# A change to a kernel

A Trainium2 kernel in raw Bass. Each change is traced through the code before it is run; then its result is given, and at the end why.

## The inputs

From the reference program:

~~~python
kernel_name = 'mk_gnn_preln_d1_gnn_r8_5683ff'
_drawn_inputs = setup_inputs
def setup_inputs(seed: int=0):
    np.random.seed(seed)
    _w = jnp.asarray
    def _rec_inputs():
        import jax
        import jax.numpy as jnp
        _gk = jax.random.key(seed)
        x = -8.776e-05 + 1 * jax.random.normal(jax.random.fold_in(_gk, 1), (1250, 512), jnp.float32)
        src = jax.random.randint(jax.random.fold_in(_gk, 2), (40000,), 0, 1250, jnp.int32)
        dst = jnp.minimum((1250 * jax.random.uniform(jax.random.fold_in(_gk, 3), (40000,)) ** 2.0).astype(jnp.int32), 9999)
        _o = jnp.argsort(dst, stable=True)
        src = src[_o]
        dst = dst[_o]
        return (x, src, dst)
    x, src, dst = _rec_inputs()
    def _L0_gnn_setup():
        import jax, jax.numpy as jnp
        import numpy as np
        N_NODES = 1250
        N_EDGES = 20000
        D_FEAT = 512
        OUT_CH = 512
        key = jax.random.key(seed)
        k1, k2, k3, k4 = jax.random.split(key, 4)
        x = jax.random.normal(k1, (N_NODES, D_FEAT), dtype=jnp.float32)
        edge_index = jax.random.randint(k2, (N_EDGES, 2), 0, N_NODES, dtype=jnp.int64)
        W = jax.random.normal(k3, (OUT_CH, 2 * D_FEAT), dtype=jnp.float32) / np.sqrt(2 * D_FEAT)
        b = jax.random.normal(k4, (OUT_CH,), dtype=jnp.float32) * 0.01
        return {'x': x, 'edge_index': edge_index, 'num_local_nodes': N_NODES, 'W': W, 'b': b}
    _L0_gnn_all = _L0_gnn_setup()
    _L0_gnn_in = {k: v for k, v in _L0_gnn_all.items() if k in ('W', 'b')}
    del _L0_gnn_all
    return {'x': x, 'src': src, 'dst': dst, 'L0_gnn_W': _L0_gnn_in['W'], 'L0_gnn_b': _L0_gnn_in['b']}
def setup_inputs(seed=0):
    import zlib
    import numpy as np
    out = dict(_drawn_inputs(seed))
    spreads = {}
    factors = {'L0_gnn_b': 4.142}
    for name, (base, spread) in spreads.items():
        noise = np.random.default_rng([zlib.crc32(name.encode()), seed]).standard_normal(out[name].shape)
        drawn = base * np.exp(spread * noise) if base else spread * noise
        out[name] = jnp.asarray(drawn.astype(out[name].dtype))
    for name, factor in factors.items():
        out[name] = (out[name] * factor).astype(out[name].dtype)
    return out
~~~

## The kernel

This version passes the check below. Lines that stand in the diff are not repeated here, as marked.

~~~python
from contextlib import ExitStack
import concourse.bass as bass
from concourse import mybir
ALU = mybir.AluOpType
ACT = mybir.ActivationFunctionType
F32 = mybir.dt.float32
F16 = mybir.dt.float16
BF16 = mybir.dt.bfloat16
I32 = mybir.dt.int32
P = 128
EPS = 1e-5
GROUP = 2
def bass_gnn_edge_messages(nc, x, src, dst, wt, bias, out):
    N, D = x.shape
    (E,) = src.shape
    KC = D // P
    NB = -(-N // P)
    LAST = N - (NB - 1) * P
    EP = max(p for p in range(1, P + 1) if E % p == 0)
    EC = E // EP
    GS = GROUP * P
# ... lines 22 to 33 stand in the diff
        def sem(name):
            return ctx.enter_context(nc.semaphore(name))
        bank = [ctx.enter_context(nc.psum_tensor(f"bank{i}", [P, 512], F32)) for i in range(8)]
        acc = sb("acc", [P, NB, D], F32)
        w_sb = sb("w_sb", [P, 2 * KC, D], F32)
        b_sb = sb("b_sb", [P, D], F32)
        iota1 = sb("iota1", [P, P], F32)
        iota16 = sb("iota16", [P, NT], F16)
        pcol = sb("pcol", [P, 1], F32)
# ... lines 43 to 49 stand in the diff
        tmp_i = sb("tmp_i", [EP, EC], I32)
# ... lines 51 to 64 stand in the diff
        ngr = sb("ngr", [P, NB], F32)
# ... lines 66 to 72 stand in the diff
        std = sb("std", [P, NB], F32)
        rstd = sb("rstd", [P, NB], F32)
        nmr = sb("nmr", [P, NB], F32)
        h = sb("h", [P, 2, D], F32)
        hT = sb("hT", [P, 2, D], F32)
        v_out = sb("v_out", [P, 2, D], F32)
# ... lines 79 to 147 stand in the diff
            sp.dma_start(out[(NB - 1) * P:N, :], acc[0:LAST, NB - 1, :]).then_inc(out_stored, 16)
            sp.wait_ge(out_stored, 32)
        @block.gpsimd
        def _(pool):
            nc.gpsimd.memset(acc[:, NB - 1, :], 0.0).then_inc(rest_zero, 1)
            nc.gpsimd.iota(iota1[:], pattern=[[1, P]], base=1, channel_multiplier=0,
                           allow_small_or_imprecise_dtypes=True).then_inc(consts, 1)
            nc.gpsimd.iota(pcol[:], pattern=[[1, 1]], base=1, channel_multiplier=1,
                           allow_small_or_imprecise_dtypes=True).then_inc(consts, 1)
            nc.gpsimd.iota(iota16[:], pattern=[[1, NT]], base=0, channel_multiplier=0,
# ... lines 158 to 163 stand in the diff
                                        ALU.subtract).then_inc(u_rest, 1)
# ... lines 165 to 182 stand in the diff
            def link(ins):
# ... lines 184 to 198 stand in the diff
                last = nc.vector.tensor_scalar(in_blk[:, b, :], blk_f[:], float(b), None, ALU.is_equal,
# ... lines 200 to 217 stand in the diff
            link(nc.vector.tensor_scalar(ngr_i[:], tot_i[:], GS.bit_length() - 1, None, ALU.arith_shift_right))
            link(nc.vector.tensor_copy(ngr[:], ngr_i[:]))
            link(nc.vector.tensor_tensor_scan(g_end[:], ones[:, 0:NB], ngr[:], 0.0, ALU.mult, ALU.add))
            link(nc.vector.tensor_tensor(g_start[:], g_end[:], ngr[:], ALU.subtract))
            link(nc.vector.tensor_scalar(off[:], g_start[:], float(GS), -1.0, ALU.mult, ALU.add))
            link(nc.vector.tensor_tensor(off[0:EP, :], off[0:EP, :], ps_cnt[0:EP, 0:NB], ALU.add))
            for b in range(NB):
# ... lines 225 to 230 stand in the diff
            link(nc.vector.tensor_copy(pos_i[:], pos[:]))
            nc.vector.tensor_scalar(pos_hi_i[:], pos_i[:], 7, None, ALU.arith_shift_right)
# ... lines 233 to 417 stand in the diff
    from concourse.bass_utils import run_bass_kernel_spmd
    nc = bacc.Bacc("TRN2", target_bir_lowering=False, num_devices=1)
    laid = {
        "x": np.ascontiguousarray(inputs["x"]),
        "src": np.ascontiguousarray(inputs["src"]),
        "dst": np.ascontiguousarray(inputs["dst"]),
        "wt": np.ascontiguousarray(np.asarray(inputs["L0_gnn_W"]).T),
        "bias": np.ascontiguousarray(inputs["L0_gnn_b"]),
    }
    args = {k: nc.dram_tensor(f"in_{k}", a.shape, mybir.dt.from_np(a.dtype), kind="ExternalInput").ap()
            for k, a in laid.items()}
    out = nc.dram_tensor("out_0", laid["x"].shape, F32, kind="ExternalOutput").ap()
    bass_gnn_edge_messages(nc, args["x"], args["src"], args["dst"], args["wt"], args["bias"], out)
    r = run_bass_kernel_spmd(nc, [{f"in_{k}": a for k, a in laid.items()}], core_ids=[0])
    return r.results[0]["out_0"]
~~~

## The check

Each version is built for the chip and then run in the instruction-level simulator with its race detector on. The run must end, and the outputs must be finite and agree with the reference within bounds. A version can fail by a data race, a semaphore race, a deadlock, NaN or inf, wrong values, a read of memory that it has not written, or a refusal by the build. The simulator fills memory that was never written with NaN and refuses most reads of bytes that still belong to an earlier tile.

## Change 1, to the kernel above

~~~diff
--- before.py
+++ after.py
@@ -22,12 +22,21 @@
     NG = (E + NB * (GS - 1)) // GS
     NT = NG * GROUP
     assert NT <= 512 and EC % NB == 0 and D == 512
-    PR = 8
-    CPB = EC // NB
+    B = 8
+    BATCHES = EC // B
+    EARLY = 2
+    PAIRS = (NB - EARLY) // 2
+    BPT = BATCHES // PAIRS
+    FIRST = BPT // 4 * 2
     R = 8
-    R4 = 4
+    FROM_DRAM = (3, 7)
+    SPREAD = [j for j in range(R) if j not in FROM_DRAM]
+    RA = len(SPREAD)
+    M4, U3 = 4, 3
     TURNS = NT // R
+    assert (NB - EARLY) % 2 == 0 and BATCHES % PAIRS == 0 and BPT % 2 == 0 and RA % (2 * U3) == 0
     v_rows = nc.dram_tensor("v_rows", [N, D], F32, kind="Internal").ap()
+    u_rows = nc.dram_tensor("u_rows", [N, D], F32, kind="Internal").ap()
     with ExitStack() as ctx:
         def sb(name, shape, dt):
             return ctx.enter_context(nc.sbuf_tensor(name, shape, dt))
@@ -43,7 +52,9 @@
         ident = sb("ident", [P, P], F32)
         earlier = sb("earlier", [P, P], F32)
         ones = sb("ones", [P, 512], F32)
-        group_no = sb("group_no", [1, NG], F32)
+        zeros = sb("zeros", [EP, P], F16)
+        iota_b = sb("iota_b", [P, P, B], F16)
+        group_no = sb("group_no", [P, NG], F32)
         eps_col = sb("eps_col", [P, 1], F32)
         src_i = sb("src_i", [EP, EC], I32)
         dst_i = sb("dst_i", [EP, EC], I32)
@@ -51,14 +62,14 @@
         blk_i = sb("blk_i", [EP, EC], I32)
         blk_f = sb("blk_f", [EP, EC], F32)
         node1 = sb("node1", [EP, EC], F32)
-        dst_f = sb("dst_f", [EP, EC], F32)
+        dst_h = sb("dst_h", [EP, EC], F16)
         in_blk = sb("in_blk", [EP, NB, EC], F32)
         cnt = sb("cnt", [EP, NB], F32)
         running = sb("running", [EP, NB, EC], F32)
         pos = sb("pos", [EP, EC], F32)
         pos_i = sb("pos_i", [EP, EC], I32)
         pos_hi_i = sb("pos_hi_i", [EP, EC], I32)
-        pos_lo = sb("pos_lo", [EP, EC], F32)
+        pos_lo = sb("pos_lo", [EP, EC], F16)
         pos_hi = sb("pos_hi", [EP, EC], F32)
         tot_i = sb("tot_i", [P, NB], I32)
         ngr_i = sb("ngr_i", [P, NB], I32)
@@ -66,7 +77,7 @@
         g_end = sb("g_end", [P, NB], F32)
         g_start = sb("g_start", [P, NB], F32)
         off = sb("off", [P, NB], F32)
-        gb_f = sb("gb_f", [1, NG], F32)
+        gb_f = sb("gb_f", [P, NG], F32)
         gb_i = sb("gb_i", [1, NG], I32)
         stats = sb("stats", [P, NB, 6], F32)
         mv = sb("mv", [P, NB, 2], F32)
@@ -79,69 +90,104 @@
         u_f = sb("u_f", [P, 2, D], F32)
         u_r = sb("u_r", [P, 2, D], F32)
         u3 = sb("u3", [P, 3, NB, D], BF16)
-        hot_lo_d = sb("hot_lo_d", [EP, PR, P], F16)
-        hot_lo_s = sb("hot_lo_s", [EP, PR, P], F16)
-        hot_hi = sb("hot_hi", [EP, PR, NT], F16)
+        hot_lo = sb("hot_lo", [EP, 2, P, B], F16)
+        hot_lo_d = sb("hot_lo_d", [EP, 2, P, B], F16)
+        hot_lo_s = sb("hot_lo_s", [EP, 2, B, P], F16)
+        hot_hi = sb("hot_hi", [EP, 2, B, NT], F16)
         slot_dst = sb("slot_dst", [P, NT + R], I32)
+        slot_src = sb("slot_src", [P, NT + R], I32)
         slot_node1 = sb("slot_node1", [P, NT], F32)
+        node0 = sb("node0", [P, NT], F32)
         window = sb("window", [P, R], I32)
+        window_u = sb("window_u", [P, len(FROM_DRAM)], I32)
         v_t = sb("v_t", [P, R, D], F32)
         hot = sb("hot", [P, R, P], F32)
-        hotT = sb("hotT", [P, R4, P], BF16)
-        pre = sb("pre", [P, R4, D], F32)
-        msg = sb("msg", [P, R4, D], F32)
+        hotT = sb("hotT", [P, U3, P], BF16)
+        pre = sb("pre", [P, RA, D], F32)
+        msg = sb("msg", [P, M4, D], F32)
         place_d, place_s = bank[0], bank[1]
         ps_hT, ps_u, ps_v, ps_cnt = bank[2], bank[3], bank[4], bank[5]
-        ps_exp = [bank[i] for i in (0, 1, 2, 3)]
+        ps_spread = [bank[i] for i in (0, 1, 2)]
         ps_hotT = [bank[i] for i in (4, 5)]
         ps_agg = [bank[i] for i in (6, 7)]
-        src_in, dst_in, x_in, w_in, b_in = (sem(n) for n in ("src_in", "dst_in", "x_in", "w_in", "b_in"))
+        src_in, dst_in, w_in, b_in = (sem(n) for n in ("src_in", "dst_in", "w_in", "b_in"))
+        x_in = [sem(f"x_in{i}") for i in range(2)]
         rest_zero = sem("rest_zero")
         consts = sem("consts")
         masks = sem("masks")
         dve_step = sem("dve_step")
-        counted = sem("counted")
-        summed = sem("summed")
+        counted, summed = sem("counted"), sem("summed")
         mv_ready, std_ready, norm_ready = sem("mv_ready"), sem("std_ready"), sem("norm_ready")
         h_ready, hT_done, hT_ready = sem("h_ready"), sem("hT_done"), sem("hT_ready")
         u_done, v_done = sem("u_done"), sem("v_done")
         u_biased, u_hi, u_rest, u_mid, u_low = (sem(n) for n in ("u_biased", "u_hi", "u_rest", "u_mid", "u_low"))
         v_copied = sem("v_copied")
         v_stored = [sem(f"v_stored{i}") for i in range(2)]
-        operands, placed = sem("operands"), sem("placed")
-        tables, nodes_ready = sem("tables"), sem("nodes_ready")
+        u_stored = [sem(f"u_stored{i}") for i in range(2)]
+        room = sem("room")
+        lo_ready, operands_d, operands_s = sem("lo_ready"), sem("operands_d"), sem("operands_s")
+        tables, nodes_ready, src_table = sem("tables"), sem("nodes_ready"), sem("src_table")
         groups_ready = sem("groups_ready")
         window_ready = sem("window_ready")
         v_landed = [sem(f"v_landed{i}") for i in range(R)]
+        uv_landed = [sem(f"uv_landed{i}") for i in range(len(FROM_DRAM))]
         hot_ready, hotT_done, hotT_ready = sem("hot_ready"), sem("hotT_done"), sem("hotT_ready")
         spread, pre_ready, msg_ready = sem("spread"), sem("pre_ready"), sem("msg_ready")
         slot_free = sem("slot_free")
         gathers_let = sem("gathers_let")
         summed_tiles, added = sem("summed_tiles"), sem("added")
         out_stored = sem("out_stored")
-        def turns(eng, body, first, last_rest):
+        def tile(i, j):
+            return i * R + j
+        def nth_spread(i, j):
+            return (i + j // R) * RA + SPREAD.index(j % R)
+        def is_spread(j):
+            return j % R in SPREAD
+        def exists(i, j):
+            return not isinstance(i, int) or 0 <= tile(i, j) < NT
+        def at_least(i, j, n):
+            return not isinstance(i, int) or tile(i, j) >= n
+        def turns(eng, step, steps):
             for j in range(R):
-                body(j, j, 0)
+                step(0, j)
             with eng.Fori(1, TURNS) as i:
                 for j in range(R):
-                    body(i * R + j, j, i)
-            for k in range(TURNS * R, last_rest):
-                body(k, k % R, k // R)
+                    step(i, j)
+            for k in range(TURNS * R, steps):
+                step(k // R, k % R)
+        def is_block(g):
+            return not isinstance(g, int) or g < NB
+        def prepare_turns(eng, block_work, batch, ahead=False):
+            def turn(o):
+                for par in range(2):
+                    own = range(FIRST) if par == 0 else range(FIRST, BPT)
+                    if ahead:
+                        block_work(o * 2 + EARLY + par, par, o)
+                    for m in own:
+                        batch(o * BPT + m, m % 2)
+                        if m == own[1] and not ahead:
+                            block_work(o * 2 + EARLY + par, par, o)
+            with eng.Fori(0, PAIRS - 1) as o:
+                turn(o)
+            turn(PAIRS - 1)
         block = ctx.enter_context(nc.Block())
         @block.sync
         def _(sp):
+            sp.dma_start(acc[:, 0:EARLY, :], x[0:EARLY * P, :].rearrange("(b p) d -> p b d", p=P)).then_inc(x_in[0], 16)
             sp.dma_start(src_i[:], src.rearrange("(p c) -> p c", p=EP)).then_inc(src_in, 16)
+            sp.dma_start(w_sb[:], wt.rearrange("(c p) o -> p c o", p=P)).then_inc(w_in, 16)
+            sp.dma_start(acc[:, EARLY:NB - 1, :],
+                         x[EARLY * P:(NB - 1) * P, :].rearrange("(b p) d -> p b d", p=P)).then_inc(x_in[1], 16)
+            sp.wait_ge(rest_zero, 1)
+            sp.dma_start(acc[0:LAST, NB - 1, :], x[(NB - 1) * P:N, :]).then_inc(x_in[1], 16)
             sp.dma_start(dst_i[:], dst.rearrange("(p c) -> p c", p=EP)).then_inc(dst_in, 16)
-            sp.dma_start(acc[:, 0:NB - 1, :],
-                         x[0:(NB - 1) * P, :].rearrange("(b p) d -> p b d", p=P)).then_inc(x_in, 16)
-            sp.wait_ge(rest_zero, 1)
-            sp.dma_start(acc[0:LAST, NB - 1, :], x[(NB - 1) * P:N, :]).then_inc(x_in, 16)
-            sp.dma_start(w_sb[:], wt.rearrange("(c p) o -> p c o", p=P)).then_inc(w_in, 16)
             sp.dma_start(b_sb[:], bias.rearrange("(a d) -> a d", a=1).to_broadcast([P, D])).then_inc(b_in, 16)
             for g in range(NB):
                 rows = P if g < NB - 1 else LAST
                 sp.wait_ge(v_copied, g + 1)
                 sp.dma_start(v_rows[g * P:g * P + rows, :], v_out[0:rows, g % 2, :]).then_inc(v_stored[g % 2], 16)
+                sp.wait_ge(u_biased, g + 1)
+                sp.dma_start(u_rows[g * P:g * P + rows, :], u_f[0:rows, g % 2, :]).then_inc(u_stored[g % 2], 16)
             sp.wait_ge(added, NG)
             sp.dma_start(out[0:(NB - 1) * P, :].rearrange("(b p) d -> p b d", p=P),
                          acc[:, 0:NB - 1, :]).then_inc(out_stored, 16)
@@ -158,6 +204,9 @@
                            allow_small_or_imprecise_dtypes=True).then_inc(consts, 1)
             nc.gpsimd.iota(group_no[:], pattern=[[1, NG]], base=0, channel_multiplier=0,
                            allow_small_or_imprecise_dtypes=True).then_inc(consts, 1)
+            nc.gpsimd.iota(iota_b[:], pattern=[[1, P], [0, B]], base=0, channel_multiplier=0,
+                           allow_small_or_imprecise_dtypes=True).then_inc(consts, 1)
+            nc.gpsimd.memset(zeros[:], 0.0).then_inc(consts, 1)
             for g in range(NB):
                 pool.wait_ge(u_hi, g + 1)
                 nc.gpsimd.tensor_tensor(u_r[:, g % 2, :], u_f[:, g % 2, :], u3[:, 0, g, :],
@@ -165,18 +214,32 @@
                 pool.wait_ge(u_mid, g + 1)
                 nc.gpsimd.tensor_tensor(u3[:, 2, g, :], u_r[:, g % 2, :], u3[:, 1, g, :],
                                         ALU.subtract).then_inc(u_low, 1)
-            pool.wait_ge(v_stored[0], 16 * -(-NB // 2))
-            pool.wait_ge(v_stored[1], 16 * (NB // 2))
+            for par in range(2):
+                pool.wait_ge(v_stored[par], 16 * ((NB + 1 - par) // 2))
+                pool.wait_ge(u_stored[par], 16 * ((NB + 1 - par) // 2))
             pool.wait_ge(window_ready, 1)
-            def gather(t, j, i):
-                if not (isinstance(t, int) and t < R):
-                    pool.wait_ge(slot_free, t - R + 1)
+            def step(i, j):
+                if exists(i, j):
+                    if at_least(i, j, R):
+                        pool.wait_ge(slot_free, tile(i, j) - R + 1)
+                        pool.sem_inc(gathers_let, 1)
+                    nc.gpsimd.indirect_dma_start(
+                        out=v_t[:, j, :], out_offset=None, in_=v_rows,
+                        in_offset=bass.IndirectOffsetOnAxis(ap=window[:, j:j + 1], axis=0),
+                    ).then_inc(v_landed[j], 16)
+                if not is_spread(j - 3) and exists(i, j - 3) and at_least(i, j - 3, 0):
+                    jj = (j - 3) % R
+                    n = FROM_DRAM.index(jj)
+                    if not at_least(i, j - 3, R):
+                        pool.wait_ge(window_ready, 2)
+                    pool.wait_ge(v_landed[jj], 16 * (i + (j - 3) // R + 1))
                     pool.sem_inc(gathers_let, 1)
-                nc.gpsimd.indirect_dma_start(
-                    out=v_t[:, j, :], out_offset=None, in_=v_rows,
-                    in_offset=bass.IndirectOffsetOnAxis(ap=window[:, j:j + 1], axis=0),
-                ).then_inc(v_landed[j], 16)
-            turns(pool, gather, 0, NT)
+                    nc.gpsimd.indirect_dma_start(
+                        out=v_t[:, jj, :], out_offset=None, in_=u_rows,
+                        in_offset=bass.IndirectOffsetOnAxis(ap=window_u[:, n:n + 1], axis=0),
+                        compute_op=ALU.add,
+                    ).then_inc(uv_landed[n], 16)
+            turns(pool, step, NT + 3)
         @block.vector
         def _(dve):
             chain = [0]
@@ -184,15 +247,34 @@
                 chain[0] += 1
                 ins.then_inc(dve_step, 1)
                 dve.wait_ge(dve_step, chain[0])
+            def statistics(first, last, part):
+                dve.wait_ge(x_in[part], 16 if part == 0 else 32)
+                for b in range(first, last):
+                    rows = P if b < NB - 1 else LAST
+                    ins = nc.vector.bn_stats(stats[0:rows, b, :], acc[0:rows, b, :])
+                link(ins)
+                for b in range(first, last):
+                    rows = P if b < NB - 1 else LAST
+                    ins = nc.vector.bn_aggr(mv[0:rows, b, :], stats[0:rows, b, :])
+                ins.then_inc(mv_ready, 1)
+            def norms(first, last, part):
+                dve.wait_ge(std_ready, part + 1)
+                link(nc.vector.reciprocal(rstd[:, first:last], std[:, first:last]))
+                nc.vector.scalar_tensor_tensor(nmr[:, first:last], mv[:, first:last, 0], -1.0, rstd[:, first:last],
+                                               ALU.mult, ALU.mult).then_inc(norm_ready, 1)
             nc.vector.memset(ones[:], 1.0)
             nc.vector.memset(eps_col[:], EPS)
+            nc.vector.memset(mv[:, NB - 1, :], 0.0)
             nc.vector.memset(slot_dst[:, NT:NT + R], 0)
-            dve.wait_ge(consts, 4)
+            nc.vector.memset(slot_src[:, NT:NT + R], 0)
+            dve.wait_ge(consts, 5)
             nc.vector.tensor_scalar(ident[:], iota1[:], pcol[:], None, ALU.is_equal)
             nc.vector.tensor_scalar(earlier[:], iota1[:], pcol[:], None, ALU.is_gt).then_inc(masks, 1)
+            statistics(0, EARLY, 0)
             dve.wait_ge(src_in, 16)
             nc.vector.tensor_scalar(blk_i[:], src_i[:], 7, None, ALU.arith_shift_right)
             link(nc.vector.tensor_scalar(tmp_i[:], src_i[:], P - 1, None, ALU.bitwise_and))
+            norms(0, EARLY, 0)
             nc.vector.tensor_scalar(node1[:], tmp_i[:], 1.0, None, ALU.add)
             link(nc.vector.tensor_copy(blk_f[:], blk_i[:]))
             for b in range(NB):
@@ -200,18 +282,14 @@
                                                ALU.add, accum_out=cnt[:, b:b + 1])
             last.then_inc(counted, 1)
             dve.wait_ge(dst_in, 16)
-            nc.vector.tensor_copy(dst_f[:], dst_i[:])
-            dve.wait_ge(x_in, 32)
-            for b in range(NB):
-                rows = P if b < NB - 1 else LAST
-                last = nc.vector.bn_stats(stats[0:rows, b, :], acc[0:rows, b, :])
-            link(last)
-            nc.vector.memset(mv[:, NB - 1, :], 0.0)
-            link(nc.vector.bn_aggr(mv[:, 0, :], stats[:, 0, :]))
-            for b in range(1, NB):
-                rows = P if b < NB - 1 else LAST
-                last = nc.vector.bn_aggr(mv[0:rows, b, :], stats[0:rows, b, :])
-            last.then_inc(mv_ready, 1)
+            nc.vector.tensor_copy(dst_h[:], dst_i[:])
+            dve.wait_ge(b_in, 16)
+            def bias_u(g, par, o):
+                dve.wait_ge(u_done, g + 1)
+                if o is not None:
+                    dve.wait_ge(u_low, g - 1)
+                    dve.wait_ge(u_stored[par], 16 * (o + 1))
+                nc.vector.tensor_tensor(u_f[:, par, :], ps_u[:], b_sb[:], ALU.add).then_inc(u_biased, 1)
             dve.wait_ge(counted, 1)
             dve.wait_ge(summed, 1)
             link(nc.vector.tensor_scalar(tot_i[:], ps_cnt[:, 16:16 + NB], float(GS - 1), None, ALU.add))
@@ -225,6 +303,7 @@
                 last = nc.vector.tensor_tensor_scan(running[:, b, :], ones[0:EP, 0:EC], in_blk[:, b, :],
                                                     off[0:EP, b:b + 1], ALU.mult, ALU.add)
             link(last)
+            bias_u(0, 0, None)
             link(nc.vector.tensor_tensor(running[:], running[:], in_blk[:], ALU.mult))
             link(nc.vector.tensor_reduce(pos[:], running[:].rearrange("p b c -> p c b"),
                                          mybir.AxisListType.X, ALU.add))
@@ -233,185 +312,225 @@
             link(nc.vector.tensor_scalar(tmp_i[:], pos_i[:], P - 1, None, ALU.bitwise_and))
             nc.vector.tensor_copy(pos_hi[:], pos_hi_i[:])
             link(nc.vector.tensor_copy(pos_lo[:], tmp_i[:]))
-            link(nc.vector.tensor_scalar(gb_f[:], group_no[:], g_end[0:1, 0:1], None, ALU.is_ge))
+            bias_u(1, 1, None)
+            statistics(EARLY, NB, 1)
+            link(nc.vector.tensor_scalar(gb_f[:], group_no[:], g_end[:, 0:1], None, ALU.is_ge))
             for b in range(1, NB - 1):
-                link(nc.vector.scalar_tensor_tensor(gb_f[:], group_no[:], g_end[0:1, b:b + 1], gb_f[:],
+                link(nc.vector.scalar_tensor_tensor(gb_f[:], group_no[:], g_end[:, b:b + 1], gb_f[:],
                                                     ALU.is_ge, ALU.add))
-            nc.vector.tensor_copy(gb_i[:], gb_f[:]).then_inc(groups_ready, 1)
-            dve.wait_ge(std_ready, 1)
-            link(nc.vector.reciprocal(rstd[:], std[:]))
-            nc.vector.scalar_tensor_tensor(nmr[:], mv[:, :, 0], -1.0, rstd[:], ALU.mult,
-                                           ALU.mult).then_inc(norm_ready, 1)
-            def place(c, j, g):
-                if not (isinstance(c, int) and c < PR):
-                    dve.wait_ge(placed, c - PR + 1)
-                cc = bass.ds(c, 1)
-                nc.vector.tensor_scalar(hot_hi[:, j % PR, :], iota16[0:EP, :], pos_hi[:, cc], None, ALU.is_equal)
-                nc.vector.tensor_scalar(hot_lo_d[:, j % PR, :], iota16[0:EP, 0:P], pos_lo[:, cc], dst_f[:, cc],
-                                        ALU.is_equal, ALU.mult)
-                nc.vector.tensor_scalar(hot_lo_s[:, j % PR, :], iota16[0:EP, 0:P], pos_lo[:, cc], node1[:, cc],
-                                        ALU.is_equal, ALU.mult).then_inc(operands, 1)
-            dve.wait_ge(b_in, 16)
-            def prepare(g, par, first):
-                for j in range(CPB):
-                    place(g * CPB + j, j, g)
-                    if j == CPB - 1:
-                        dve.wait_ge(u_done, g + 1)
-                        if not first:
-                            dve.wait_ge(u_low, g - 1)
-                        nc.vector.tensor_tensor(u_f[:, par, :], ps_u[:], b_sb[:], ALU.add).then_inc(u_biased, 1)
-            prepare(0, 0, True)
-            prepare(1, 1, True)
-            with dve.Fori(1, NB // 2) as g2:
-                prepare(g2 * 2, 0, False)
-                prepare(g2 * 2 + 1, 1, False)
-            dve.wait_ge(placed, EC)
+            nc.vector.tensor_copy(gb_i[:], gb_f[0:1, :]).then_inc(groups_ready, 1)
+            norms(EARLY, NB, 1)
+            def batch(m, par):
+                dve.wait_ge(room, m + 1)
+                cols = bass.ds(m * B, B)
+                def over_slots(t):
+                    return t[:, cols].rearrange("p (a c) -> p a c", a=1).to_broadcast([EP, P, B])
+                nc.vector.tensor_tensor(hot_lo[:, par], iota_b[0:EP], over_slots(pos_lo),
+                                        ALU.is_equal).then_inc(lo_ready, 1)
+                for c in range(B):
+                    nc.vector.tensor_scalar(hot_hi[:, par, c, :], iota16[0:EP, :], pos_hi[:, bass.ds(m * B + c, 1)],
+                                            None, ALU.is_equal)
+                dve.wait_ge(lo_ready, m + 1)
+                nc.vector.tensor_tensor(hot_lo_d[:, par], hot_lo[:, par], over_slots(dst_h),
+                                        ALU.mult).then_inc(operands_d, 1)
+            prepare_turns(dve, bias_u, batch)
+            dve.wait_ge(room, BATCHES + 2)
             nc.vector.tensor_copy(slot_dst[:, 0:NT], place_d[:, 0:NT]).then_inc(tables, 1)
             nc.vector.tensor_copy(slot_node1[:], place_s[:, 0:NT]).then_inc(nodes_ready, 1)
             dve.wait_ge(nodes_ready, 1)
-            def one_hot(t, j):
-                if not (isinstance(t, int) and t < R):
-                    dve.wait_ge(summed_tiles, t - R + 1)
-                nc.vector.tensor_scalar(hot[:, j % R, :], iota1[:], slot_node1[:, bass.ds(t, 1)], None,
+            link(nc.vector.tensor_scalar(node0[:], slot_node1[:], -1.0, 0.0, ALU.add, ALU.max))
+            nc.vector.scalar_tensor_tensor(
+                slot_src[:, 0:NT].rearrange("p (g t) -> p g t", t=GROUP),
+                gb_f[:].rearrange("p (g a) -> p g a", a=1).to_broadcast([P, NG, GROUP]), float(P),
+                node0[:].rearrange("p (g t) -> p g t", t=GROUP), ALU.mult, ALU.add).then_inc(src_table, 1)
+            def one_hot(i, j):
+                if at_least(i, j, R):
+                    dve.wait_ge(summed_tiles, tile(i, j) - R + 1)
+                nc.vector.tensor_scalar(hot[:, j % R, :], iota1[:], slot_node1[:, bass.ds(tile(i, j), 1)], None,
                                         ALU.is_equal).then_inc(hot_ready, 1)
-            one_hot(0, 0)
-            one_hot(1, 1)
-            def step(k, j, i):
-                static = isinstance(k, int)
-                if not static or k + 2 < NT:
-                    one_hot(k + 2, j + 2)
-                if not static or k < NT:
+            for j in range(3):
+                one_hot(0, j)
+            def step(i, j):
+                if is_spread(j) and exists(i, j):
+                    n = SPREAD.index(j)
                     dve.wait_ge(v_landed[j], 16 * (i + 1))
-                    dve.wait_ge(spread, k + 1)
-                    if not (static and k < R4):
-                        dve.wait_ge(msg_ready, k - R4 + 1)
-                    nc.vector.tensor_tensor(pre[:, j % R4, :], v_t[:, j, :], ps_exp[j % R4][:],
+                    dve.wait_ge(spread, nth_spread(i, j) + 1)
+                    nc.vector.tensor_tensor(pre[:, n, :], v_t[:, j, :], ps_spread[n % U3][:],
                                             ALU.add).then_inc(pre_ready, 1)
-                if j % 2 == 0 and not (static and k < 4):
-                    s = k // 2 - 2 if static else i * (R // 2) + (j // 2 - 2)
-                    dve.wait_ge(summed_tiles, 2 * s + 2)
-                    if not (static and s == 0):
+                if exists(i, j + 3):
+                    one_hot(i, j + 3)
+                if j % GROUP == 0 and at_least(i, j, 2 * GROUP):
+                    s = i * (R // GROUP) + (j // GROUP - 2)
+                    dve.wait_ge(summed_tiles, s * GROUP + GROUP)
+                    if at_least(i, j, 2 * GROUP + 1):
                         dve.wait_ge(added, s)
                     b = dve.value_load(gb_i[0:1, bass.ds(s, 1)], min_val=0, max_val=NB - 1)
                     a = acc[:, bass.ds(b, 1), :].rearrange("p a d -> p (a d)")
-                    nc.vector.tensor_tensor(a, a, ps_agg[(j // 2) % 2][:], ALU.add).then_inc(added, 1)
-            turns(dve, step, 0, NT + 3)
+                    nc.vector.tensor_tensor(a, a, ps_agg[(j // GROUP) % 2][:], ALU.add).then_inc(added, 1)
+            turns(dve, step, NT + 3)
         @block.scalar
         def _(act):
-            act.wait_ge(mv_ready, 1)
-            nc.scalar.activation(std[:], mv[:, :, 1], ACT.Sqrt, bias=eps_col[:]).then_inc(std_ready, 1)
-            act.wait_ge(norm_ready, 1)
             def normalize(g, par):
                 nc.scalar.activation(h[:, par, :], acc[:, bass.ds(g, 1), :].rearrange("p a d -> p (a d)"),
                                      ACT.Relu, bias=nmr[:, bass.ds(g, 1)],
                                      scale=rstd[:, bass.ds(g, 1)]).then_inc(h_ready, 1)
-            for g in range(NB):
-                par = g % 2
-                if g >= 2:
-                    act.wait_ge(hT_done, g - 1)
-                normalize(g, par)
+            def turned_h(g, par):
                 act.wait_ge(hT_done, g + 1)
-                if g >= 2:
-                    act.wait_ge(v_done, g - 1)
                 nc.scalar.copy(hT[:, par, :], ps_hT[:]).then_inc(hT_ready, 1)
+            def parts(g, par, o):
                 act.wait_ge(v_done, g + 1)
-                if g >= 2:
-                    act.wait_ge(v_stored[par], 16 * (g // 2))
+                if o is not None:
+                    act.wait_ge(v_stored[par], 16 * (o + 1))
                 nc.scalar.copy(v_out[:, par, :], ps_v[:]).then_inc(v_copied, 1)
                 act.wait_ge(u_biased, g + 1)
-                nc.scalar.copy(u3[:, 0, g, :], u_f[:, par, :]).then_inc(u_hi, 1)
+                nc.scalar.copy(u3[:, 0, bass.ds(g, 1), :].rearrange("p a d -> p (a d)"),
+                               u_f[:, par, :]).then_inc(u_hi, 1)
                 act.wait_ge(u_rest, g + 1)
-                nc.scalar.copy(u3[:, 1, g, :], u_r[:, par, :]).then_inc(u_mid, 1)
+                nc.scalar.copy(u3[:, 1, bass.ds(g, 1), :].rearrange("p a d -> p (a d)"),
+                               u_r[:, par, :]).then_inc(u_mid, 1)
+            act.wait_ge(mv_ready, 1)
+            nc.scalar.activation(std[:, 0:EARLY], mv[:, 0:EARLY, 1], ACT.Sqrt, bias=eps_col[:]).then_inc(std_ready, 1)
+            act.wait_ge(norm_ready, 1)
+            for g in range(EARLY):
+                normalize(g, g)
+            turned_h(0, 0)
+            turned_h(1, 1)
+            parts(0, 0, None)
+            act.wait_ge(mv_ready, 2)
+            nc.scalar.activation(std[:, EARLY:NB], mv[:, EARLY:NB, 1], ACT.Sqrt,
+                                 bias=eps_col[:]).then_inc(std_ready, 1)
+            parts(1, 1, None)
+            act.wait_ge(norm_ready, 2)
+            normalize(2, 0)
+            turned_h(2, 0)
+            normalize(3, 1)
+            def block_work(g, par, o):
+                parts(g, par, o)
+                if is_block(g + 1):
+                    turned_h(g + 1, 1 - par)
+                if is_block(g + 2):
+                    normalize(g + 2, par)
+            def batch(m, par):
+                act.wait_ge(lo_ready, m + 1)
+                for c in range(B):
+                    ins = nc.scalar.activation(hot_lo_s[:, par, c, :], hot_lo[:, par, :, c], ACT.Copy,
+                                               scale=node1[:, bass.ds(m * B + c, 1)])
+                ins.then_inc(operands_s, 1)
+            prepare_turns(act, block_work, batch)
             act.wait_ge(tables, 1)
             nc.scalar.copy(window[:], slot_dst[:, 0:R]).then_inc(window_ready, 1)
-            def turned(t, j):
-                act.wait_ge(hotT_done, t + 1)
-                if not (isinstance(t, int) and t < R4):
-                    act.wait_ge(spread, t - R4 + 1)
-                nc.scalar.copy(hotT[:, j % R4, :], ps_hotT[j % 2][:, 0:P]).then_inc(hotT_ready, 1)
+            act.wait_ge(src_table, 1)
+            for n, j in enumerate(FROM_DRAM):
+                ins = nc.scalar.copy(window_u[:, n:n + 1], slot_src[:, j:j + 1])
+            ins.then_inc(window_ready, 1)
+            def turned(i, j):
+                n = SPREAD.index(j % R)
+                act.wait_ge(hotT_done, nth_spread(i, j) + 1)
+                nc.scalar.copy(hotT[:, n % U3, :], ps_hotT[n % 2][:, 0:P]).then_inc(hotT_ready, 1)
             turned(0, 0)
-            def step(k, j, i):
-                static = isinstance(k, int)
-                if not static or k + 1 < NT:
-                    turned(k + 1, j + 1)
-                act.wait_ge(pre_ready, k + 1)
-                if not (static and k < R4):
-                    act.wait_ge(summed_tiles, k - R4 + 1)
-                nc.scalar.activation(msg[:, j % R4, :], pre[:, j % R4, :], ACT.Relu).then_inc(msg_ready, 1)
-                nc.scalar.copy(window[:, j:j + 1], slot_dst[:, bass.ds(k + R, 1)]).then_inc(slot_free, 1)
-            turns(act, step, 0, NT)
+            def step(i, j):
+                if is_spread(j + 1) and exists(i, j + 1):
+                    turned(i, j + 1)
+                if is_spread(j):
+                    act.wait_ge(pre_ready, nth_spread(i, j) + 1)
+                    taken = pre[:, SPREAD.index(j), :]
+                else:
+                    act.wait_ge(uv_landed[FROM_DRAM.index(j)], 16 * (i + 1))
+                    taken = v_t[:, j, :]
+                if at_least(i, j, M4):
+                    act.wait_ge(summed_tiles, tile(i, j) - M4 + 1)
+                nc.scalar.activation(msg[:, j % M4, :], taken, ACT.Relu).then_inc(msg_ready, 1)
+                if not is_spread(j):
+                    n = FROM_DRAM.index(j)
+                    nc.scalar.copy(window_u[:, n:n + 1], slot_src[:, bass.ds(tile(i, j) + R, 1)])
+                nc.scalar.copy(window[:, j:j + 1], slot_dst[:, bass.ds(tile(i, j) + R, 1)]).then_inc(slot_free, 1)
+            turns(act, step, NT)
         @block.tensor
         def _(pe):
-            pe.wait_ge(masks, 1)
-            pe.wait_ge(counted, 1)
-            nc.tensor.matmul(ps_cnt[0:EP, 0:NB], earlier[0:EP, 0:EP], cnt[:], start=True, stop=True)
-            nc.tensor.matmul(ps_cnt[:, 16:16 + NB], ones[0:EP, 0:P], cnt[:], start=True, stop=True).then_inc(summed, 1)
-            pe.wait_ge(w_in, 16)
-            def place(c, j, start, stop):
-                pe.wait_ge(operands, c + 1)
-                nc.tensor.matmul(place_d[:, 0:NT], hot_lo_d[:, j % PR, :], hot_hi[:, j % PR, :],
-                                 start=start, stop=stop)
-                nc.tensor.matmul(place_s[:, 0:NT], hot_lo_s[:, j % PR, :], hot_hi[:, j % PR, :],
-                                 start=start, stop=stop).then_inc(placed, 1)
-            for g in range(NB):
-                par = g % 2
+            def turn_h(g, par):
                 pe.wait_ge(h_ready, g + 1)
-                if g >= 1:
-                    pe.wait_ge(hT_ready, g)
                 for c in range(KC):
                     last = nc.tensor.transpose(ps_hT[:, c * P:(c + 1) * P], h[:, par, c * P:(c + 1) * P], ident[:])
                 last.then_inc(hT_done, 1)
-                for j in range(CPB // 2):
-                    place(g * CPB + j, j, g == 0 and j == 0, False)
+            def product(g, par, o):
                 pe.wait_ge(hT_ready, g + 1)
-                if g >= 1:
+                if not (isinstance(g, int) and g == 0):
                     pe.wait_ge(u_biased, g)
-                    pe.wait_ge(v_copied, g)
                 for c in range(KC):
                     last = nc.tensor.matmul(ps_u[:], hT[:, par, c * P:(c + 1) * P], w_sb[:, c, :],
                                             start=(c == 0), stop=(c == KC - 1))
                 last.then_inc(u_done, 1)
+                if not (isinstance(g, int) and g == 0):
+                    pe.wait_ge(v_copied, g)
                 for c in range(KC):
                     last = nc.tensor.matmul(ps_v[:], hT[:, par, c * P:(c + 1) * P], w_sb[:, KC + c, :],
                                             start=(c == 0), stop=(c == KC - 1))
                 last.then_inc(v_done, 1)
-                for j in range(CPB // 2, CPB):
-                    place(g * CPB + j, j, False, g == NB - 1 and j == CPB - 1)
+            pe.sem_inc(room, 2)
+            pe.wait_ge(masks, 1)
+            turn_h(0, 0)
+            pe.wait_ge(hT_ready, 1)
+            turn_h(1, 1)
+            pe.wait_ge(w_in, 16)
+            product(0, 0, None)
+            pe.wait_ge(counted, 1)
+            nc.tensor.matmul(ps_cnt[0:EP, 0:NB], earlier[0:EP, 0:EP], cnt[:], start=True, stop=True)
+            nc.tensor.matmul(ps_cnt[:, 16:16 + NB], ones[0:EP, 0:P], cnt[:], start=True, stop=True).then_inc(summed, 1)
+            product(1, 1, None)
+            turn_h(2, 0)
+            pe.wait_ge(consts, 6)
+            for table in (place_d, place_s):
+                nc.tensor.matmul(table[:, 0:NT], zeros[:], iota16[0:EP, :], start=True, stop=False,
+                                 skip_group_check=True)
+            def block_work(g, par, o):
+                product(g, par, o)
+                if is_block(g + 1):
+                    turn_h(g + 1, 1 - par)
+            def batch(m, par):
+                pe.wait_ge(operands_d, m + 1)
+                pe.wait_ge(operands_s, m + 1)
+                for c in range(B):
+                    end = isinstance(m, int) and m == BATCHES - 1 and c == B - 1
+                    nc.tensor.matmul(place_d[:, 0:NT], hot_lo_d[:, par, :, c], hot_hi[:, par, c, :],
+                                     start=False, stop=end, skip_group_check=True)
+                    last = nc.tensor.matmul(place_s[:, 0:NT], hot_lo_s[:, par, c, :], hot_hi[:, par, c, :],
+                                            start=False, stop=end, skip_group_check=True)
+                last.then_inc(room, 1)
+            prepare_turns(pe, block_work, batch, ahead=True)
             pe.wait_ge(nodes_ready, 1)
             pe.wait_ge(groups_ready, 1)
             pe.wait_ge(u_low, NB)
-            def turn(t, j):
-                pe.wait_ge(hot_ready, t + 1)
-                if not (isinstance(t, int) and t < 2):
-                    pe.wait_ge(hotT_ready, t - 1)
-                nc.tensor.transpose(ps_hotT[j % 2][:, 0:P], hot[:, j % R, :], ident[:]).then_inc(hotT_done, 1)
-            turn(0, 0)
-            cur = [None]
-            def step(k, j, i):
-                static = isinstance(k, int)
-                if not static or k + 1 < NT:
-                    turn(k + 1, j + 1)
-                if not static or k < NT:
-                    pe.wait_ge(hotT_ready, k + 1)
-                    if not (static and k < R4):
-                        pe.wait_ge(pre_ready, k - R4 + 1)
-                    if j % 2 == 0:
-                        s = k // 2 if static else i * (R // 2) + j // 2
-                        cur[0] = pe.value_load(gb_i[0:1, bass.ds(s, 1)], min_val=0, max_val=NB - 1)
-                    for part in range(3):
-                        last = nc.tensor.matmul(ps_exp[j % R4][:], hotT[:, j % R4, :],
-                                                u3[:, part, bass.ds(cur[0], 1), :].rearrange("p a d -> p (a d)"),
-                                                start=(part == 0), stop=(part == 2))
-                    last.then_inc(spread, 1)
-                if not (static and k < 2):
-                    t, jj = k - 2, (j - 2) % R
-                    pe.wait_ge(msg_ready, t + 1)
-                    if jj % 2 == 0 and not (static and t < 4):
-                        s = t // 2 if static else i * (R // 2) + (j // 2 - 1)
-                        pe.wait_ge(added, s - 1)
-                    nc.tensor.matmul(ps_agg[(jj // 2) % 2][:], hot[:, jj, :], msg[:, jj % R4, :],
-                                     start=(jj % 2 == 0), stop=(jj % 2 == 1)).then_inc(summed_tiles, 1)
-            turns(pe, step, 0, NT + 2)
+            group_block = [None]
+            def turn_hot(i, j):
+                n = SPREAD.index(j % R)
+                pe.wait_ge(hot_ready, tile(i, j) + 1)
+                nc.tensor.transpose(ps_hotT[n % 2][:, 0:P], hot[:, j % R, :], ident[:]).then_inc(hotT_done, 1)
+            turn_hot(0, 0)
+            turn_hot(0, 1)
+            def step(i, j):
+                if exists(i, j):
+                    if j % GROUP == 0:
+                        group_block[0] = pe.value_load(gb_i[0:1, bass.ds(i * (R // GROUP) + j // GROUP, 1)],
+                                                       min_val=0, max_val=NB - 1)
+                    if is_spread(j):
+                        n = SPREAD.index(j)
+                        pe.wait_ge(hotT_ready, nth_spread(i, j) + 1)
+                        for part in range(3):
+                            last = nc.tensor.matmul(
+                                ps_spread[n % U3][:], hotT[:, n % U3, :],
+                                u3[:, part, bass.ds(group_block[0], 1), :].rearrange("p a d -> p (a d)"),
+                                start=(part == 0), stop=(part == 2))
+                        last.then_inc(spread, 1)
+                if is_spread(j + 2) and exists(i, j + 2):
+                    turn_hot(i, j + 2)
+                if at_least(i, j, 2):
+                    t = (j - 2) % R
+                    if t % GROUP == 0 and not exists(i, j + 2):
+                        pe.wait_ge(added, (tile(i, j) - 2) // GROUP - 1)
+                    pe.wait_ge(msg_ready, tile(i, j) - 1)
+                    nc.tensor.matmul(ps_agg[(t // GROUP) % 2][:], hot[:, t, :], msg[:, t % M4, :],
+                                     start=(t % GROUP == 0), stop=(t % GROUP == GROUP - 1)).then_inc(summed_tiles, 1)
+            turns(pe, step, NT + 2)
 def kernel(**inputs):
     import numpy as np
     import concourse.bacc as bacc
~~~

### Trace

1. Hunks in order.
- Constants: with N=1250, E=40000: NB=10, LAST=98, EP=125, EC=320, NG=166, NT=332. New: B=8, BATCHES=40, PAIRS=4, BPT=10, FIRST=4, SPREAD=[0,1,2,4,5,6], RA=6, U3=3, M4=4; TURNS=41 as before; DRAM `u_rows`.
- Buffers: `zeros`, `iota_b`, wider `group_no`/`gb_f`, fp16 `dst_h`/`pos_lo`, batched `hot_*`, `slot_src`, `node0`, `window_u`, resized `pre`, `msg`, `hotT`.
- Banks: `ps_spread` on 0-2, `ps_hotT` 4-5, `ps_agg` 6-7. Semaphores: `x_in[2]`, `u_stored`, `room`, `lo_ready`, `operands_d/s`, `src_table`, `uv_landed`.
- SP reorders loads and stores `u_rows`; Pool adds two constants and an accumulating gather; DVE, ACT and PE bodies are rewritten.

2. Asserts: 8%2=0, 40%4=0, 10%2=0, 6%6=0, NT=332≤512, 320%10=0. All hold.

3. SBUF bytes per partition. `acc`, `w_sb`, `b_sb` 38912; `iota1`, `iota16`, `pcol`, `ident`, `earlier`, `ones`, `zeros`, `iota_b`, `group_no`, `eps_col` 7224 (46136). Six EPxEC 32-bit buffers 7680, `dst_h` 640, `in_blk` and `running` 25600, `cnt` 40, `pos`, `pos_i`, `pos_hi_i`, `pos_hi` 5120, `pos_lo` 640 (85856). Small tables, `gb_*`, `stats`, `mv` about 1970 (87826). `h`, `hT`, `v_out`, `u_f`, `u_r` 20480; `u3` 30720; `hot_lo*` 12288; `hot_hi` 10624; slot tables 5376; `v_t` 16384; `hot` 4096; `hotT` 768; `pre` 12288; `msg` 8192; windows 40. Total about 209,080. The Trainium skill's SBUF page gives about 208 KiB usable, 212,992. It fits by roughly 3.9 KB.

4. Constants and values. `consts` reaches 6: four old iotas, `iota_b`, `zeros`. DVE waits 5, PE waits 6 before the zero matmuls. fp16 holds dst ≤1249, pos_lo ≤127 and iota16 ≤331 exactly. `zeros` times finite iota gives 0 over all 332 columns with `start=True`, so later `start=False` matmuls add onto written elements. `stop` falls at m=3*10+9=39, an int.

5. Start-up order. DVE `statistics(0, 2, 0)` gives mv_ready 1, ACT std_ready 1, DVE norm_ready 1. ACT normalizes 0 and 1; PE turns 0, waits `hT_ready` 1, turns 1, runs product 0, then counts. Can PE product(1) and DVE block each other? It needs u_biased 1, which DVE gives after `summed`, already issued by PE. Its V half needs v_copied 1 from ACT `parts(0, 0, None)`, whose u_rest comes from Pool. DVE `bias_u(1)` needs only u_done 2. Then mv_ready 2, std_ready 2, norm_ready 2 follow in turn; ACT `parts(1)` needs u_biased 2, already given. No cycle.
`mv[:, NB - 1, :]` is zeroed before aggregation, so partitions 98-127 read by Sqrt are written.

6. Batches. `room` starts at 2; DVE batch m waits m+1: batch 2 waits 3, PE batch 0 done. That completion follows operands_s and operands_d, so `hot_lo`, `hot_lo_d`, `hot_lo_s`, `hot_hi` of that parity are free. ACT writes only after `lo_ready` m+1, hence after room. The parity of o*10+m is m%2. The closing wait 42 equals 2+40.

7. Blocks inside batches, g=2: PE product(2) needs hT_ready 3, u_biased 2, v_copied 2; turn_h(3) needs h_ready 4 from `normalize(3, 1)`. DVE and ACT do batches 0 and 1 without waiting for PE's matmuls, then bias_u(2) waits u_done 3, u_low 1, u_stored[0] 16; ACT parts(2) gives v_copied 3, turned_h(3), normalize(4). PE product(3), before batch 4, then finds all of these. Middle g=5 (o=1, par=1): `u_stored[1]` ≥32 covers blocks 1 and 3. Last g=9: `is_block(10)` stops the extra turn. u_f and v_out reuse is guarded by the stores, so two stores never fly on one parity's semaphore together.

8. New tables. `node0` is linked; `slot_src` is gb*128+node0. Could an empty slot leave the DRAM rows? node0 is clamped to 0 and gb ≤9, giving at most 1152 for an empty slot, within 1250. The tail columns are zeroed. Pool waits 80 on each parity of both stores before gathering.

9. Accumulating gathers. At j=6 tile 3 waits window_ready 2 and `v_landed[3]` 16; at i=1, j=2 tile 7 waits 16*(1-1+1)=16. Middle i=20, j=6: tile 163, count 21. Tail j=6, i=41: tile 331 waits 16*42, and slot 3 has 42 tiles. The full wait precedes the accumulate, as the DMA page asks. It is issued from GpSimd, as that page requires. `window_u` for t+8 precedes the `slot_free` increment on ACT, which the plain gather t+8 awaited.

10. PE spread bank reuse: where is the wait for the DVE read of three spreads back? It lies four tiles back (tile 8 after tile 4). Step 7 waited `msg_ready` 6, so tile 4's pre is finished. `pre` itself is protected by v_landed, whose gather awaited slot_free of the tile eight back. `hotT` reuse: turned(t+1) replaces tile t-3, whose pre_ready ACT already awaited. `ps_hotT`: turn_hot(9) at step 7 replaces tile 6, awaited at step 6.

11. `ps_agg` reuse seems unguarded in the loop, since `added` is awaited only if `not exists(i, j + 2)`. At even tile T, group (T-2)/2 needs DVE's add from step T-2. `turn_hot(i, j + 2)` waits hot_ready T+3, issued by DVE at step T-1, after that add in FIFO order; T+2 is even and always a spread slot. Tail: T=330 waits added 163, T=332 waits 164, as needed.

12. Is `hot` of DRAM tile 331 ready before its aggregation at step 333? The last turn_hot waited only 331. Step 332's added ≥164 comes from DVE step 330, after one_hot(331) at step 328. Closed. Final adds: step 334 gives s=165 with summed 332; `added` reaches 166 and SP stores.

13. Phase change. Banks 0-1 wait `nodes_ready`; bank 2's last read is hT_ready 10; bank 4's last `ps_v` read precedes u_low 10; bank 5's count reads precede `hot_ready`.

14. New operands: the ACT Copy takes a [125,1] fp32 scale, which the ScalarE page allows; stationary step 8 is inside the weight-load range. Broadcast views are two-input DVE streams starting at partition 0. The remaining doubt is builder acceptance of these views and `skip_group_check`. The riskiest access is the `ps_agg` overwrite, closed by `pe.wait_ge(hot_ready, tile(i, j) + 1)`. The forecast is a pass.

Verdict before the run: it passes the check (chance of passing: 77 in 100).

### Result

The version passed the check.

## Why change 1 passed

A near version failed with a data race:

~~~text
PsumBankConflict: PSUM bank conflict (core 0): PE WRITE(bank6) and the earlier DVE READ(bank6) both use PSUM bank 6, partitions 0-31, and nothing orders them: the earlier instruction is DVE instruction #1236 and engine PE is only synchronized with DVE instructions through #1234.
Prior Instruction I-1583 : DVE TensorTensor out=[dt.float32@acc_set:R[DVE_tmp_1588][[5120, 128], [1, 512]]] in=[dt.float32@acc_set:R[DVE_tmp_1588][[5120, 128], [1, 512]], dt.float32@bank6_set:[[512, 128], [1, 512]]] op=AluOpType.add  update:S[added]++1
[cut]
~~~

From that version to this one:

~~~diff
--- before.py
+++ after.py
@@ -526,4 +526,6 @@
                 if at_least(i, j, 2):
                     t = (j - 2) % R
+                    if t % GROUP == 0 and not exists(i, j + 2):
+                        pe.wait_ge(added, (tile(i, j) - 2) // GROUP - 1)
                     pe.wait_ge(msg_ready, tile(i, j) - 1)
                     nc.tensor.matmul(ps_agg[(t // GROUP) % 2][:], hot[:, t, :], msg[:, t % M4, :],
~~~

The easiest place to break is the end of PE's turns, where the two `ps_agg` banks are reused. Even groups use bank 6, so group 164 (tiles 328 and 329) overwrites it at PE step 330, after DVE has added group 162 at DVE step 328.

Inside the loop `turn_hot(i, j + 2)` hides the need for a wait. At even step k its `hot_ready` count comes from DVE step k-1, after the add at step k-2. At step 330 tile 332 does not exist, so that wait is gone. What remains is `msg_ready` 329, which reaches back through `pre_ready` only to the `pre` add of tile 328. In the same DVE step the one-hot of tile 331 and then the group add follow.

That likely gives the message's numbers: synchronized through #1234 (`pre`), conflict with #1236 (the `acc` add reading bank 6). The added `pe.wait_ge(added, (tile(i, j) - 2) // GROUP - 1)` waits for 163 at step 330, which covers group 162, and for 164 at step 332, which covers group 163 in bank 7. The step 332 conflict was not run separately.

The deciding rule is in the message, and in the Trainium skill's PSUM page: two engines must not touch one bank and quadrant unordered.

The trace in hindsight. The forecast was right. Step 11 decided it: it found the `hot_ready` order inside the loop and the two tail waits, 163 and 164, on the line that separates the two versions. Step 12 correctly drew the order of the last `hot` tile from the same wait.

Step 1 wrongly lists `msg` among the resized buffers: it keeps four slots, and only `pre` and `hotT` change size. Step 14 names only the `hot_ready` wait as closing the `ps_agg` overwrite; the near version had that wait and failed, since in the tail only the `added` wait of step 11 closes it.

One figure recounts differently. Step 3 says "about 1970" for the small tables: nine [.., NB] tables give 360, `gb_f` and `gb_i` 1328, `stats` 240 and `mv` 80, in all 2008. The total becomes 209,120, about 3,700 bytes below about 212,800.

The result settles step 14's doubt about the broadcast views and `skip_group_check` for this build and simulator, and that the buffers fit in this build. It settles nothing about a chip.

To carry over. When a PSUM bank's reuse in a pipelined loop is ordered only through another instruction's wait, check the last turns where that instruction is skipped, and find what then orders the overwrite after the bank's last read.
